# A change to a kernel

A Trainium2 kernel in Tile. Each change is traced through the code before it is run; then its result is given, and at the end why.

## The inputs

The reference program's inputs, by name, type and shape:

~~~text
x: float32 [8, 256, 256]
ctx_1024: float32 [8, 77, 256]
mask_BxSxS2_bk1: bool [8, 256, 77]
L0_attn_w_attn: float32 [256, 768]
L0_attn_b_attn: float32 [768]
L0_attn_w_proj: float32 [256, 256]
L0_attn_b_proj: float32 [256]
L0_xattn_Wq: float32 [256, 1024]
L0_xattn_Wk: float32 [256, 1024]
L0_xattn_Wv: float32 [256, 1024]
L0_xattn_Wo: float32 [1024, 256]
L0_ffn_Wg: float32 [256, 8]
L0_ffn_W1: float32 [8, 256, 1024]
L0_ffn_b1: float32 [8, 1024]
L0_ffn_W2: float32 [8, 1024, 256]
L0_ffn_b2: float32 [8, 256]
L1_attn_W_attn: float32 [768, 256]
L1_attn_b_attn: float32 [768]
L1_attn_W_proj: float32 [256, 256]
L1_attn_b_proj: float32 [256]
L1_xattn_Wq: float32 [16, 256, 64]
L1_xattn_Wk: float32 [16, 256, 64]
L1_xattn_Wv: float32 [16, 256, 64]
L1_xattn_bq: float32 [16, 64]
L1_xattn_bk: float32 [16, 64]
L1_xattn_bv: float32 [16, 64]
L1_xattn_Wo: float32 [1024, 256]
L1_xattn_bo: float32 [256]
L1_ffn_router_w: float32 [8, 256]
L1_ffn_rg: float32 [8, 256, 1024]
L1_ffn_ru: float32 [8, 256, 1024]
L1_ffn_rd: float32 [8, 1024, 256]
L1_ffn_sg: float32 [256, 2048]
L1_ffn_su: float32 [256, 2048]
L1_ffn_sd: float32 [2048, 256]
L2_attn_W_qkv: float32 [768, 256]
L2_attn_proj: float32 [16, 16, 128]
L2_attn_W_out: float32 [256, 256]
L2_attn_b_out: float32 [256]
L2_xattn_q_w: float32 [256, 256]
L2_xattn_q_b: float32 [256]
L2_xattn_kv_w: float32 [512, 256]
L2_xattn_kv_b: float32 [512]
L2_xattn_qn_w: float32 [16]
L2_xattn_qn_b: float32 [16]
L2_xattn_kn_w: float32 [16]
L2_xattn_kn_b: float32 [16]
L2_xattn_out_w: float32 [256, 256]
L2_xattn_out_b: float32 [256]
L2_ffn_router_w: float32 [256, 14]
L2_ffn_rms_w: float32 [14, 256]
L2_ffn_w1: float32 [14, 256, 512]
L2_ffn_w2: float32 [14, 512, 256]
L2_ffn_rms_w_s: float32 [2, 256]
L2_ffn_w1_s: float32 [2, 256, 512]
L2_ffn_w2_s: float32 [2, 512, 256]
L3_attn_rms_w: float32 [256]
L3_attn_in_proj_w: float32 [1288, 256]
L3_attn_conv_w: float32 [768, 4]
L3_attn_conv_b: float32 [768]
L3_attn_dt_bias: float32 [8]
L3_attn_A_log: float32 [8]
L3_attn_Dp: float32 [8]
L3_attn_norm_w: float32 [512]
L3_attn_out_proj_w: float32 [256, 512]
L3_xattn_Wq: float32 [256, 256]
L3_xattn_bq: float32 [256]
L3_xattn_Wk: float32 [256, 256]
L3_xattn_bk: float32 [256]
L3_xattn_Wv: float32 [256, 256]
L3_xattn_bv: float32 [256]
L3_xattn_Wp: float32 [256, 256]
L3_xattn_bp: float32 [256]
L3_ffn_W_exp: float32 [256, 1024]
L3_ffn_b_exp: float32 [1024]
L3_ffn_up_weights: float32 [10, 512, 2, 2]
L3_ffn_up_bias: float32 [1024]
L3_ffn_down_weights: float32 [10, 512, 2, 2]
L3_ffn_W_con: float32 [1024, 256]
L3_ffn_b_con: float32 [256]
L3_ffn_down_bias: float32 [256]
~~~

## The kernel

This version passes the check below. Parts that the changes do not touch are left out, as marked.

~~~python
import math
from contextlib import ExitStack
import concourse.bass as bass
import concourse.tile as tile
from concourse import mybir
from concourse.masks import make_identity
F32 = mybir.dt.float32
BF = mybir.dt.bfloat16
I32 = mybir.dt.int32
U32 = mybir.dt.uint32
U8 = mybir.dt.uint8
AF = mybir.ActivationFunctionType
ALU = mybir.AluOpType
AX = mybir.AxisListType
PSUM = bass.MemoryType.PSUM
DRAM = bass.MemoryType.DRAM
P = 128
NB = 8
S = 256
D = 256
NT = 16
NBLK = 4
H = 16
SC = 77
NC = NB * SC
# ... lines 26 to 47 left out
class Build:
# ... lines 49 to 55 left out
        self.wp = pool("wp", 5)
        self.sm = pool("sm", 4)
# ... lines 58 to 60 left out
        self.X = [None] * NT
# ... lines 62 to 65 left out
    def t(self, pool, shape, tag, dt=F32, bufs=None):
        self.n += 1
        return pool.tile(list(shape), dt, tag=tag, name=f"{tag}_{self.n}", **({} if bufs is None else {"bufs": bufs}))
    def ps(self):
        return self.t(self.psp, [P, 512], "ps")
    def psb(self):
        return self.t(self.psp, [P, 1024], "ps", BF)
    def copy(self, out, in_):
        self.flip ^= 1
        if self.flip:
            self.nc.vector.tensor_copy(out, in_)
        else:
            self.nc.scalar.copy(out, in_)
# ... lines 79 to 84 left out
    def mm(self, out, pairs):
        last = len(pairs) - 1
        for i, (lhsT, rhs) in enumerate(pairs):
            self.nc.tensor.matmul(out, lhsT, rhs, start=(i == 0), stop=(i == last))
    def fm(self, name):
        at, w = FM[name]
# ... lines 91 to 97 left out
    def row(self, name):
        r, at, w = ROWS[name]
        return self.rows(r)[:, at : at + w]
# ... lines 101 to 111 left out
        self.ident = self.t(c, [P, P], "ident")
# ... lines 113 to 115 left out
        self.onesb = self.t(c, [P, P], "onesb", BF)
# ... lines 117 to 146 left out
        ps = self.ps()
# ... lines 148 to 164 left out
        self.X[i] = t
# ... lines 166 to 174 left out
    def xt(self, k, i):
        return self.XT[i // 4][:, k, (i % 4) * P : (i % 4 + 1) * P]
    def xtb(self, k, b):
        return self.XT[b // 2][:, k, (b % 2) * S : (b % 2 + 1) * S]
    def transpose_to(self, out, src, n):
        rows = src.shape[0]
        ps = self.ps()
        for k in range(n):
            self.nc.tensor.transpose(ps[:, k * rows : (k + 1) * rows], src[:, k * P : (k + 1) * P], self.ident[:rows, :rows])
        self.copy(out, ps[:, : n * rows].rearrange("p (k n) -> p k n", k=n))
# ... lines 185 to 203 left out
        self.nc.vector.tensor_reduce(out, in_, AX.X, ALU.max, apply_absolute_value=True)
# ... lines 205 to 208 left out
        self.nc.scalar.activation(out, t, AF.Identity, bias=nc_)
# ... lines 210 to 221 left out
    def quant_w(self, pool, w1, w, wT, n):
        nc = self.nc
        W = self.load_w(w, 2, n * P)
# ... lines 225 to 229 left out
        for at in range(0, n, 4):
# ... lines 231 to 244 left out
        for at in range(0, n, 4):
# ... lines 246 to 258 left out
        ps = self.ps()
# ... lines 260 to 278 left out
    def l0_attn(self):
        nc, a = self.nc, self.a
        h16 = lambda t: t.rearrange("p (h d) -> p h d", d=16)
        with ExitStack() as ctx:
            w1 = ctx.enter_context(self.tc.tile_pool(name="l0a1", bufs=1))
            with self.tc.tile_pool(name="l0aw", bufs=2) as ww:
                W = self.quant_w(ww, w1, a["L0_attn_w_attn"], a["L0_attn_w_attnT"], 6)
                Wp = self.quant_w(ww, w1, a["L0_attn_w_proj"], a["L0_attn_w_projT"], 2)
            w2 = ctx.enter_context(self.tc.tile_pool(name="l0a2", bufs=2))
            w3 = ctx.enter_context(self.tc.tile_pool(name="l0a3", bufs=3))
# ... lines 289 to 311 left out
            def qkv(b):
# ... lines 313 to 385 left out
                kp = pads[0]
# ... lines 387 to 405 left out
            def weights(qd, kd, gp):
                e = [self.t(w2, [P, 8, P * (t + 1)], f"e{t}") for t in range(2)]
                for t in range(2):
                    n = P * (t + 1)
                    z = self.t(w2, [P, 8], "z")
                    for j in range(4):
# ... lines 412 to 414 left out
                        for gi in range(2):
                            hh = 4 * gi + j
# ... lines 417 to 422 left out
            def weigh(e, vd, gp, b):
# ... lines 424 to 457 left out
                po = self.ps()[:, :D].rearrange("p (t h d) -> p t h d", t=2, h=8)
# ... lines 459 to 503 left out
    def cross64(self, pre, bias, mask, row):
        nc, a = self.nc, self.a
        with ExitStack() as ctx:
            w1 = ctx.enter_context(self.tc.tile_pool(name=pre + "1", bufs=1))
            w2 = ctx.enter_context(self.tc.tile_pool(name=pre + "2", bufs=2))
            w3 = ctx.enter_context(self.tc.tile_pool(name=pre + "3", bufs=3))
# ... lines 510 to 512 left out
            Wo = self.load_w(a[pre + "_Wo"], 8, 256)
            kT = self.t(w1, [P, 8, NC], "kT")
# ... lines 515 to 541 left out
            def values(b):
                V = self.t(w2, [SC, 1024], "V")
# ... lines 544 to 554 left out
            def weights(b, qT):
                Pt = []
                for t in range(2):
# ... lines 558 to 561 left out
                    for hf in range(2):
                        two = [self.ps()[:, : 4 * SC].rearrange("p (h s) -> p h s", h=4) for par in range(2)]
# ... lines 564 to 573 left out
                        for par in range(2):
                            psv = two[par]
                            po = pr[:, 8 * hf + par : 8 * hf + 8 : 2, :]
# ... lines 577 to 605 left out
            def outputs(Pt, V, between):
                oT = self.t(w2, [P, 8, S], "oT")
                ahead = [turned(Pt, 0), turned(Pt, 1)]
                for n in range(8):
                    next(between, None)
                    po = self.ps()
# ... lines 612 to 627 left out
            V = values(0)
            for b in range(NB):
                between = queries(b + 1) if b + 1 < NB else iter(())
                oT = outputs(Pt, V, between)
                for _ in between:
                    pass
                if b + 1 < NB:
                    Pt = weights(b + 1, self.q_next)
                    V = values(b + 1)
# ... lines 637 to 676 left out
        ps = self.ps()
# ... lines 678 to 691 left out
        before = self.t(pool, [P, NT + 1, E], "before", BF)
# ... lines 693 to 697 left out
        ps = self.ps()[:, : (NT + 1) * E].rearrange("p (i e) -> p i e", e=E)
# ... lines 699 to 739 left out
        rows = self.t(pool, [P, n_tiles], "rrows", I32)
        nc.vector.tensor_scalar(rows, te, part, None, ALU.add)
        nc.vector.tensor_scalar(first, first, float(SL), None, ALU.mult)
        at = self.t(pool, [P, NT, E], "rat")
# ... lines 744 to 761 left out
        for at in range(0, n, 4 * P):
# ... lines 763 to 797 left out
        more = get(self.t(pool, [P, nb], "more", bufs=4), "_v")
# ... lines 799 to 807 left out
        W1, W2, more = expert
# ... lines 809 to 812 left out
        ps = self.ps()
# ... lines 814 to 834 left out
        ps = self.ps()
# ... lines 836 to 852 left out
    def l0_ffn(self):
        nc, a = self.nc, self.a
        with ExitStack() as ctx:
            w1 = ctx.enter_context(self.tc.tile_pool(name="l0f1", bufs=1))
            w2 = ctx.enter_context(self.tc.tile_pool(name="l0f2", bufs=2))
# ... lines 858 to 864 left out
            nc.scalar.activation(s, s, AF.Exp)
            nc.vector.tensor_scalar(s, s, 1.0, None, ALU.add)
            nc.vector.reciprocal(s, s)
# ... lines 868 to 870 left out
            for i in range(NT):
                ps = self.ps()
                nc.tensor.transpose(ps[:8, :P], comb[:, i, :], self.ident)
                cT = self.t(w2, [8, P], "combT")
                self.copy(cT, ps[:8, :P])
                po = self.ps()
                nc.tensor.matmul(po[:, :D], cT, b2, start=True, stop=True)
                nc.vector.tensor_tensor(acc[i], po[:, :D], self.X[i], ALU.add)
            slots, rows = self.route(w1, hot, 8, 256, N0)
            fetch = lambda j: self.fetch(w2, j, "L0_ffn", rows, 8, 8) if j < N0 else None
            ahead = [fetch(0), fetch(1)]
            for i in range(NT):
                self.scatter(xg, slots, i, self.X[i])
            for j in range(N0):
                self.routed_tile(w2, j, ahead[j % 2], 8, xg, eo, AF.Gelu_apprx_tanh, False, True)
                ahead[j % 2] = fetch(j + 2)
            for i in range(NT):
                self.collect(w2, eo, slots, lambda k, i: v[:, i, k : k + 1], acc, i)
    def expert(self, pool, XT, W1, W2, nf, func, src, acc, comb, e, bias, last, W3=None, between=None):
        nc = self.nc
        for blk in range(NBLK):
            if between is not None:
                between()
            hT = self.t(pool, [P, nf, 512], "hT")
            for f in range(nf):
                ps = self.ps()
                self.mm(ps, [(W1[:, k, f * P : (f + 1) * P], XT[blk][:, k, :]) for k in range(2)])
                nc.scalar.activation(hT[:, f, :], ps, func, **({"bias": bias(f)} if bias else {}))
                if W3 is not None:
# ... lines 900 to 902 left out
            for t in range(4):
# ... lines 904 to 906 left out
                if comb is None:
# ... lines 908 to 914 left out
    def combine(self, pool, hot, vals, E):
        out = []
        for k in range(2):
            o = self.t(pool, [P, NT, E], f"comb{k}")
            self.nc.vector.tensor_tensor(o, hot[k], vals[:, :, k : k + 1].to_broadcast([P, NT, E]), ALU.mult)
            out.append(o)
        self.nc.vector.tensor_tensor(out[0], out[0], out[1], ALU.add)
        return out[0]
    def scores(self, qT, kT, b, t, gp, j):
        nc = self.nc
        n = P * (t + 1)
        ps = self.ps().rearrange("p (g s) -> p g s", g=2)
        r = slice(32 * j, 32 * j + 16)
        for gi in range(2):
            g = 2 * gp + gi
            nc.tensor.matmul(
                ps[:, gi, :n], qT[r, g, b * S + t * P : b * S + (t + 1) * P], kT[r, g, b * S : b * S + n], start=True, stop=False
# ... lines 932 to 934 left out
    def l1_attn(self):
        nc, a = self.nc, self.a
        with ExitStack() as ctx:
            w1 = ctx.enter_context(self.tc.tile_pool(name="l1a1", bufs=1))
            w2 = ctx.enter_context(self.tc.tile_pool(name="l1a2", bufs=2))
# ... lines 940 to 943 left out
            mxps, vps = [], []
            for n in range(2):
                mxps.append([self.t(w1, [P, 4, 4, 32], f"mxp{n}{t}") for t in range(2)])
                for m in mxps[n]:
                    nc.gpsimd.memset(m, 0.0)
                v = self.t(w1, [P, 2, H, 32], f"vp{n}")
                nc.gpsimd.memset(v, 0.0)
                nc.gpsimd.memset(v[:, :, :, 16:17], 1.0)
                vps.append(v)
            rows = [slice(32 * j, 32 * j + 32) for j in range(4)]
            many = lambda m, n: m.unsqueeze(1).to_broadcast([P, n, m.shape[1]])
            later = self.t(w1, [P, 2 * P], "later", BF)
            nc.vector.memset(later[:, :P], 0.0)
            nc.vector.tensor_copy(later[:, P:], self.causb)
            unit = self.t(w1, [P, 2 * P], "unit", BF)
# ... lines 959 to 961 left out
            def project_in(b):
                q = self.t(w2, [P, 4, S], "qT")
                k = self.t(w2, [P, 4, S], "kT")
                for o, off in ((k, 512), (q, 0)):
                    for g in range(0, 4, 2):
                        ps = self.ps().rearrange("p (m s) -> p m s", m=2)
                        for m in range(2):
                            c = off + (g + m) * P
                            self.mm(ps[:, m, :], [(Wqk[:, n, c : c + P], self.xtb(n, b)) for n in range(2)])
                        if off:
                            nc.vector.tensor_tensor(
                                o[:, g : g + 2, :], ps, bk[:, g : g + 2].unsqueeze(2).to_broadcast([P, 2, S]), ALU.add
                            )
                        else:
                            for m in range(2):
                                nc.scalar.activation(o[:, g + m, :], ps[:, m, :], AF.Identity, bias=bq[:, g + m : g + m + 1])
                v = vps[b % 2]
                ps = self.ps()
                for t in range(2):
                    self.mm(ps[:, t * D : (t + 1) * D], [(self.xt(n, 2 * b + t), Wv[:, n, :]) for n in range(2)])
                nc.vector.tensor_tensor(
                    v[:, :, :, :16],
                    ps.rearrange("p (t h d) -> p t h d", t=2, h=H),
                    self.row("l1_bv").rearrange("p (h d) -> p h d", h=H).unsqueeze(1).to_broadcast([P, 2, H, 16]),
                    ALU.add,
                )
                return q, k, v
            def shift(b, q, k):
                q2 = self.t(w2, [P, 4, S], "q2")
                for t in range(2):
                    n = P * (t + 1)
                    mxp = mxps[b % 2][t]
                    for gs in ((0, 1, 2, 3),) if t == 0 else ((0, 1), (2, 3)):
                        ps = mats(gs, n)
                        for j in range(4):
                            nc.tensor.matmul(ps[j], self.identb, many(later[:, 2 * P - n :], len(gs)), start=True, stop=False)
                        for i, g in enumerate(gs):
                            for j, r in enumerate(rows):
                                nc.tensor.matmul(
                                    ps[j][:, i, :], q[r, g, t * P : (t + 1) * P], k[r, g, :n], start=False, stop=(g == gs[-1])
                                )
                        for j in range(4):
                            nc.vector.tensor_reduce(
                                mxp[:, gs[0] : gs[-1] + 1, j, 16], ps[j], AX.X, ALU.max, negate=True
                            )
                    pt = self.ps().rearrange("p (g s) -> p g s", g=4)
                    for g in range(4):
                        nc.tensor.transpose(pt[:, g, :], mxp[:, g].rearrange("p j d -> p (j d)"), self.ident)
                    c = slice(t * P, (t + 1) * P)
                    nc.vector.tensor_tensor(q2[:, :, c], pt, q[:, :, c], ALU.add)
                return q2
            def weights(q2, k):
                e = {}
                for c, gs in ((0, (0, 1)), (0, (2, 3)), (1, (0, 1, 2, 3))):
# ... lines 1016 to 1019 left out
                    for i, g in enumerate(gs):
                        for j, r in enumerate(rows):
                            nc.tensor.matmul(
                                ps[j][:, i, :], k[r, g, c * P : (c + 1) * P], q2[r, g, c * P :], start=False, stop=(g == gs[-1])
                            )
                    o = self.t(w2, [P, 4, len(gs), n], "e", bufs=5)
                    for j in range(4):
                        nc.scalar.activation(o[:, j], ps[j], AF.Exp, scale=0.25)
                    for i, g in enumerate(gs):
                        e[c, g] = o[:, :, i, :]
                return e
            def weigh(b, e, v):
                o = self.t(w2, [P, 4, S], "oT")
                for gp in range(2):
                    ps = self.ps().rearrange("p (g s) -> p g s", g=2)
                    for i in range(2):
                        g = 2 * gp + i
                        for c in range(2):
                            for j, r in enumerate(rows):
                                nc.tensor.matmul(
                                    ps[r, i, c * P :], v[:, c, 4 * g + j, :], e[c, g][:, j, :], start=(c == 0), stop=(c == 1)
                                )
                    self.copy(o[:, 2 * gp : 2 * gp + 2, :], ps)
                self.heads_out(b, o, Wp, "l1_bo", w2)
            q, k, v = project_in(0)
            q2 = shift(0, q, k)
            for b in range(NB):
                e = weights(q2, k)
                prev = (b, e, v)
                if b + 1 < NB:
# ... lines 1050 to 1056 stand in the diff
            for g in range(4):
# ... lines 1058 to 1064 stand in the diff
    def project(self, i, o, W, row, pool):
        oT = self.t(pool, [P, 2, P], "oT2")
        self.transpose_to(oT, o, 2)
        res = self.add_row(i, self.row(row))
        ps = self.ps()
        self.mm(ps[:, :D], [(oT[:, k, :], W[:, k, :]) for k in range(2)])
        self.finish(i, ps[:, :D], res)
    def l1_ffn(self):
        nc, a = self.nc, self.a
        CAP, SLOTS = 320, 2560
        with ExitStack() as ctx:
            w1 = ctx.enter_context(self.tc.tile_pool(name="l1f1", bufs=1))
            w2 = ctx.enter_context(self.tc.tile_pool(name="l1f2", bufs=2))
# ... lines 1078 to 1083 left out
            nc.vector.tensor_tensor(s, s, r.unsqueeze(2).to_broadcast([P, NT, 8]), ALU.mult)
# ... lines 1085 to 1088 left out
            nc.vector.reciprocal(den, den)
            cum, _ = self.rank(w1, hot, 8)
            wk, dst, src = [], [], []
            for k in range(2):
# ... lines 1093 to 1096 left out
                nc.vector.tensor_reduce(slot, m, AX.X, ALU.add)
# ... lines 1098 to 1109 left out
                wk.append(w), dst.append(di), src.append(si)
            for i in range(NT):
                self.scatter(xg, dst, i, self.X[i])
            acc = self.accs(w1)
            for hf in range(2):
                c = slice(hf * 1024, (hf + 1) * 1024)
# ... lines 1116 to 1118 left out
                self.expert(w2, self.XT, Wg, Wd, 8, AF.Silu, acc if hf else self.X, acc, None, 0, None, False, W3=Wu)
            for e in range(8):
# ... lines 1121 to 1131 left out
                for f in range(8):
                    c = slice(f * P, (f + 1) * P)
# ... lines 1134 to 1139 left out
                for at, n in parts:
                    ps = self.ps()
                    self.mm(ps[:n, :D], [(hT[:, f, at : at + n], Wd[:, f, :]) for f in range(8)])
                    y = self.t(w2, [P, D], "y", bufs=3)
                    self.copy(y[:n, :], ps[:n, :D])
                    nc.sync.dma_start(eo[e * CAP + at : e * CAP + at + n, :], y[:n, :])
            for i in range(NT):
                for k in range(2):
                    y = self.t(w2, [P, D], f"gy{k}", bufs=3)
                    nc.gpsimd.indirect_dma_start(
                        out=y[:],
                        out_offset=None,
                        in_=eo[:],
                        in_offset=bass.IndirectOffsetOnAxis(ap=src[k][:, i : i + 1], axis=0),
# ... lines 1154 to 1230 stand in the diff
        bc = lambda t: t[:rows].unsqueeze(2).to_broadcast([rows, n, 16])
        bw = lambda t: t[:rows].unsqueeze(1).to_broadcast([rows, n, 16])
        m = self.t(self.sm, [P, 32], "hm")[:, :n]
        nc.vector.tensor_reduce(m[:rows], q, AX.X, ALU.add)
        nc.vector.tensor_scalar(m[:rows], m[:rows], 1.0 / 16, None, ALU.mult)
        nc.vector.tensor_tensor(q, q, bc(m), ALU.subtract)
        sq = self.t(pool, [P, 512], "sq")[:rows, : n * 16].rearrange("p (n d) -> p n d", d=16)
        nc.scalar.activation(sq, q, AF.Square)
        v = self.t(self.sm, [P, 32], "hv")[:, :n]
        nc.vector.tensor_reduce(v[:rows], sq, AX.X, ALU.add)
        self.rsqrt(v[:rows], v[:rows], 1.0 / 16, 1e-6)
        nc.vector.tensor_tensor(q, q, bc(v), ALU.mult)
        nc.gpsimd.tensor_tensor(q, q, bw(wb[:, 0:16]), ALU.mult)
        nc.gpsimd.tensor_tensor(q, q, bw(wb[:, 16:32]), ALU.add)
    def l2_xattn(self):
        nc, a = self.nc, self.a
        with ExitStack() as ctx:
            w1 = ctx.enter_context(self.tc.tile_pool(name="l2x1", bufs=1))
            w2 = ctx.enter_context(self.tc.tile_pool(name="l2x2", bufs=2))
            W = self.load_w(a["L2_xattn_W"], 2, 1024)
# ... lines 1251 to 1257 stand in the diff
                nc.gpsimd.memset(z, 0.0)
            for z in kpad + vps:
                nc.gpsimd.memset(z[:, :, 16:17], 1.0)
            rows = [slice(32 * j, 32 * j + 32) for j in range(4)]
            kT = self.t(w1, [P, 4, NC], "kT")
            for n, at in enumerate(range(0, NC, P)):
# ... lines 1264 to 1275 stand in the diff
                ps = self.ps()
                self.mm(ps[:SC, :D], [(self.cT[:, k, b * SC : (b + 1) * SC], W[:, k, 512:768]) for k in range(2)])
                nc.vector.tensor_tensor(
                    v[:SC, :, :16],
                    ps[:SC, :D].rearrange("p (h d) -> p h d", h=H),
                    self.row("l2x_kvb")[:SC, D:].rearrange("p (h d) -> p h d", h=H),
                    ALU.add,
                )
                q = self.t(w2, [P, 2, D], "q")
                ps = self.ps()
                for t in range(2):
                    self.mm(ps[:, t * D : (t + 1) * D], [(self.xt(k, 2 * b + t), W[:, k, :256]) for k in range(2)])
                nc.vector.tensor_tensor(
                    q,
                    ps.rearrange("p (t n) -> p t n", t=2),
                    self.row("l2x_qb").unsqueeze(1).to_broadcast([P, 2, D]),
                    ALU.add,
                )
                self.head_norm(w2, q.rearrange("p t (h d) -> p (t h) d", d=16), 32, self.row("l2x_qn"))
                qp = qpad[b % 3]
                qh = q.rearrange("p t (h d u) -> p t h d u", h=H, u=2)
                ev, od = qh[:, :, :, :, 0], qh[:, :, :, :, 1]
                cs = lambda n: rope[:, :, n, :].unsqueeze(2).to_broadcast([P, 2, H, 8])
                for c, (x, y, op) in enumerate(((0, 1, ALU.subtract), (1, 0, ALU.add))):
                    u1 = self.t(w2, [P, 2, H, 8], "u1")
                    u2 = self.t(w2, [P, 2, H, 8], "u2")
                    eng = nc.vector if c else nc.gpsimd
                    eng.tensor_tensor(u1, ev, cs(x), ALU.mult)
# ... lines 1304 to 1317 stand in the diff
                            nc.tensor.matmul(
# ... lines 1319 to 1328 stand in the diff
                e = []
                for gp in range(2):
                    ps = [self.ps()[:SC].rearrange("p (g s) -> p g s", g=2) for j in range(4)]
                    for i in range(2):
                        for j, r in enumerate(rows):
                            g = 2 * gp + i
                            nc.tensor.matmul(
                                ps[j][:, i, :], kT[r, g, b * SC : (b + 1) * SC], q2[r, g, :], start=True, stop=True
                            )
                    o = self.t(w2, [SC, 4, 2, S], "e", bufs=3)
                    for j in range(4):
                        nc.scalar.activation(o[:, j], ps[j], AF.Exp, scale=0.25)
                    e.append(o)
                return e
            def weigh(b, e, v):
                o = self.t(w2, [P, 4, S], "oT")
                for gp in range(2):
                    ps = self.ps().rearrange("p (g s) -> p g s", g=2)
                    for i in range(2):
                        for j, r in enumerate(rows):
                            h = 4 * (2 * gp + i) + j
                            nc.tensor.matmul(ps[r, i, :], v[:SC, h, :], e[gp][:, j, i, :], start=True, stop=True)
                    self.copy(o[:, 2 * gp : 2 * gp + 2, :], ps)
                self.heads_out(b, o, W[:, :, 768:1024], "l2x_ob", w2)
            ahead = [queries(0), queries(1)]
            q2 = shift(0, ahead[0][0])
            for b in range(NB):
                e, v = weights(b, q2), ahead[0][1]
                ahead.pop(0)
# ... lines 1358 to 1365 stand in the diff
        out = []
        for i in range(NT):
            if i % 4 == 0:
                out.append(self.t(pool, [P, 2, 512], f"xr{i // 4}"))
            x = self.t(self.tmp, [P, D], "xb")
            self.nc.gpsimd.tensor_scalar(x, self.X[i], r[:, i : i + 1], 1.0, ALU.mult, ALU.mult)
            if each is not None:
                each(i, x)
            self.transpose_to(out[-1][:, :, (i % 4) * P : (i % 4 + 1) * P], x, 2)
        return out
    def l2_ffn(self):
        nc, a = self.nc, self.a
        self.l3_hold()
        with ExitStack() as ctx:
            w1 = ctx.enter_context(self.tc.tile_pool(name="l2f1", bufs=1))
# ... lines 1381 to 1389 left out
            nc.vector.reciprocal(den, den)
            nc.vector.tensor_tensor(v[:, :, 0:2], v[:, :, 0:2], den.to_broadcast([P, NT, 2]), ALU.mult)
# ... lines 1392 to 1394 left out
            with ExitStack() as inner:
                w3 = inner.enter_context(self.tc.tile_pool(name="l2fs", bufs=1))
                w4 = inner.enter_context(self.tc.tile_pool(name="l2fh", bufs=2))
                xr = self.normed_xT(w3, 1.1920929e-07, lambda i, x: self.scatter(xg, slots, i, x))
                for n in range(2):
                    t = self.t(self.wp, [P, 2048], "w")
# ... lines 1401 to 1407 left out
                    self.expert(
                        w4, xr, W1, W2, 4, AF.Silu, acc if n else self.X, acc, None, 0, None, False,
                        between=lambda: next(prep, None),
                    )
            w2 = ctx.enter_context(self.tc.tile_pool(name="l2f2", bufs=2))
            fetch = lambda j: self.fetch(w2, j, "L2_ffn", rows, 4, 2) if j < N2 else None
            ahead = [fetch(0), fetch(1)]
            for j in range(N2):
                next(prep, None)
                self.routed_tile(w2, j, ahead[j % 2], 4, xg, eo, AF.Silu, True, False)
                ahead[j % 2] = fetch(j + 2)
# ... lines 1419 to 1422 left out
    def l3_attn(self):
        nc, a = self.nc, self.a
        with ExitStack() as ctx:
            w1 = ctx.enter_context(self.tc.tile_pool(name="l3a1", bufs=1))
            w2 = ctx.enter_context(self.tc.tile_pool(name="l3a2", bufs=2))
            w3 = ctx.enter_context(self.tc.tile_pool(name="l3a3", bufs=3))
# ... lines 1429 to 1431 left out
            Wo = self.load_w(a["L3_attn_Wo"], 4, 256)
            Wt = self.t(w1, [P, 2, 8], "Wt")
            nc.sync.dma_start(Wt, Wi[:, 1280:].rearrange("(k p) n -> p k n", p=P))
            for w, name, n in ((Wz, "l3_rw", 2), (Wx, "l3_rw", 2), (Wt, "l3_rw", 2), (Wo, "l3_nw", 4)):
# ... lines 1436 to 1445 left out
            maskb = self.t(w1, [P, 3, P], "maskb", BF)
# ... lines 1447 to 1449 left out
            bt = lambda t: t.unsqueeze(1).to_broadcast([P, NT, 8])
# ... lines 1451 to 1455 left out
            nc.vector.tensor_tensor(z, ps, bt(self.row("l3_dtb")), ALU.add)
            nc.scalar.activation(u, z, AF.Abs)
            nc.scalar.activation(u, u, AF.Exp, scale=-1.0)
            nc.vector.tensor_scalar(s2, u, 2.0, None, ALU.add)
            nc.vector.reciprocal(s2, s2)
# ... lines 1461 to 1469 left out
            nc.scalar.activation(na, self.row("l3_al"), AF.Exp)
# ... lines 1471 to 1482 left out
            for b in range(NB):
                xp = self.t(w2, [P, 6, S + 3], "xpad")
                nc.gpsimd.memset(xp[:, :, 0:3], 0.0)
                for c in range(0, 6, 2):
# ... lines 1487 to 1495 left out
                    self.copy(xp[:, c : c + 2, 3:], ps.rearrange("p (m s) -> p m s", m=2))
# ... lines 1497 to 1508 left out
                for t in range(2):
# ... lines 1510 to 1513 left out
                    zs.append(o)
                xd = self.t(w2, [P, 2, 8, 64], "xd")
                xs = self.t(w1, [P, 2, 8, 64], "xs")
                for t in range(2):
                    ps = self.ps()
                    for c in range(4):
                        nc.tensor.transpose(ps[:, c * P : (c + 1) * P], cv[:, c, t * P : (t + 1) * P], self.ident)
                    pv = ps.rearrange("p (h d) -> p h d", h=8)
                    bc = lambda v: v.unsqueeze(2).to_broadcast([P, 8, 64])
                    nc.vector.tensor_tensor(xd[:, t], pv, bc(dt[:, 2 * b + t, :]), ALU.mult)
                    nc.vector.tensor_tensor(xs[:, t], pv, bc(self.row("l3_dp")), ALU.mult)
# ... lines 1525 to 1528 left out
                self.copy(G, ps[:, :384])
                py = [self.ps() for t in range(2)]
                for h in range(8):
                    ps = self.ps()
                    col = lambda t: ad[:, 2 * b + t, h : h + 1].to_broadcast([P, P])
# ... lines 1534 to 1536 left out
                    E = self.t(w3, [P, 384], "E")
                    for t, c in ((0, slice(0, S)), (1, slice(S, 384))):
                        nc.scalar.activation(E[:, c], ps[:, c], AF.Exp, bias=ncs[:, 2 * b + t, h : h + 1])
                    nc.vector.tensor_tensor(E, E, G, ALU.mult)
                    hs = slice(h * 64, (h + 1) * 64)
                    self.mm(py[0][:, hs], [(E[:, :P], xd[:, 0, h, :])])
                    self.mm(py[1][:, hs], [(E[:, P:S], xd[:, 0, h, :]), (E[:, S:], xd[:, 1, h, :])])
                for t in range(2):
# ... lines 1545 to 1549 left out
                    r2 = self.t(self.sm, [P, 1], "r2")
# ... lines 1551 to 1555 left out
                    nc.gpsimd.tensor_tensor(x2, self.X[i], self.X[i], ALU.add)
                    ps = self.ps()
                    self.mm(ps[:, :D], [(yT[:, k, :], Wo[:, k, :]) for k in range(4)])
# ... lines 1559 to 1563 left out
        rows = q.shape[0]
# ... lines 1565 to 1573 left out
    def l3_xattn(self):
        nc, a = self.nc, self.a
        with ExitStack() as ctx:
            w1 = ctx.enter_context(self.tc.tile_pool(name="l3x1", bufs=1))
            w2 = ctx.enter_context(self.tc.tile_pool(name="l3x2", bufs=2))
            W = self.load_w(a["L3_xattn_W"], 2, 1024)
# ... lines 1580 to 1585 left out
            for b in range(NB):
                kv = self.t(w2, [P, 513], "kv")
# ... lines 1588 to 1604 left out
                nc.vector.tensor_tensor(
                    q,
                    ps.rearrange("p (t n) -> p t n", t=2),
                    self.row("l3x_bq").unsqueeze(1).to_broadcast([P, 2, D]),
# ... lines 1609 to 1611 left out
                for t in range(2):
# ... lines 1613 to 1617 left out
                    z = self.t(self.sm, [P, 2, 8], "z")
                    nc.vector.reciprocal(z, ps[:, :, P:])
                    o = self.t(w2, [P, D], "o")
                    for g in range(2):
                        nc.vector.tensor_tensor(
                            o[:, g * P : (g + 1) * P].rearrange("p (h d) -> p h d", h=8),
                            ps[:, g, :P].rearrange("p (h d) -> p h d", h=8),
                            z[:, g, :].unsqueeze(2).to_broadcast([P, 8, 16]),
# ... lines 1626 to 1628 left out
                    self.project(2 * b + t, o, W[:, :, 768:1024], "l3x_bp", w2)
    def l3_hold(self):
        if self.l3w is not None:
# ... lines 1632 to 1637 left out
    def l3_prep(self, pool):
# ... lines 1639 to 1668 left out
        ps = self.ps()
        for f in range(8):
            nc.tensor.transpose(ps[:, f : f + 1], ub[0:1, f * P : (f + 1) * P], self.ident[0:1, 0:1])
        nc.vector.tensor_tensor(bu, ps[:, :8], self.fm("l3f_ub"), ALU.add)
        for f in range(0, 8, 2):
            ps = self.ps()
            for m in range(2):
                for k in range(2):
                    nc.tensor.transpose(
                        ps[:, m * D + k * P : m * D + (k + 1) * P], dn[:, k, (f + m) * P : (f + m + 1) * P], self.ident
                    )
            self.copy(wd[:, f : f + 2, :], ps.rearrange("p (m n) -> p m n", m=2))
    def l3_ffn(self):
        nc = self.nc
        new = self.l3_hold()
        with ExitStack() as ctx:
            w1 = ctx.enter_context(self.tc.tile_pool(name="l3f1", bufs=1))
            w2 = ctx.enter_context(self.tc.tile_pool(name="l3f2", bufs=2))
# ... lines 1687 to 1690 left out
            bias = self.t(w1, [P, D], "bias")
            nc.vector.tensor_tensor(bias, self.row("l3f_bc"), self.row("l3f_bd"), ALU.add)
            acc = self.accs(w1)
            for i in range(NT):
                nc.gpsimd.tensor_tensor(acc[i], self.X[i], bias, ALU.add)
            self.expert(w2, self.XT, up, wd, 8, AF.Gelu, acc, acc, None, 0, lambda f: bu[:, f : f + 1], True)
    def store(self, out):
        o = out.rearrange("b (t p) d -> (b t) p d", p=P)
        for i in range(NT):
            self.nc.sync.dma_start(o[i], self.X[i])
LAYERS = ("l0_attn", "l0_xattn", "l0_ffn", "l1_attn", "l1_xattn", "l1_ffn", "l2_attn", "l2_xattn", "l2_ffn", "l3_attn", "l3_xattn", "l3_ffn")
def build(tc, a, out, layers=LAYERS):
    with ExitStack() as ctx:
        g = Build(tc, a, ctx)
        g.setup()
        g.load_x()
        for l in layers:
            if l == "l0_xattn":
                g.cross64("L0_xattn", False, None, None)
            elif l == "l1_xattn":
                g.cross64("L1_xattn", True, a["mask"], g.row("l1x_bo"))
# ... lines 1712 to 1714 left out
def layout(inp):
    import numpy as np
    g = {k: np.asarray(v) for k, v in inp.items()}
    T = lambda w: np.ascontiguousarray(w.T)
    cols = lambda v: np.ascontiguousarray(v.reshape(-1, P).T)
    def pad16(w):
        o = np.zeros(w.shape[:-1] + (16, 32), w.dtype)
        o[..., :16] = w.reshape(w.shape[:-1] + (16, 16))
        return o.reshape(w.shape[:-1] + (512,))
    fm = np.zeros((P, NFM), np.float32)
    def put(name, v):
        at, w = FM[name]
        assert v.shape == (P, w), (name, v.shape)
# ... lines 1728 to 1736 left out
    for n in "qkv":
        put(f"l1x_b{n}", cols(g[f"L1_xattn_b{n}"].reshape(-1)))
    put("l2f_rw", cols(g["L2_ffn_rms_w_s"].reshape(-1)))
    put("l3_rw", cols(g["L3_attn_rms_w"]))
    put("l3_nw", cols(g["L3_attn_norm_w"]))
    put("l3_cw", np.ascontiguousarray(g["L3_attn_conv_w"].reshape(6, P, 4).transpose(1, 0, 2).reshape(P, 24)))
    put("l3_cb", cols(g["L3_attn_conv_b"]))
    put("l3f_ub", cols(g["L3_ffn_up_bias"]))
    rows = np.zeros((NROW, ROWW), np.float32)
    def putr(name, v):
        r, at, w = ROWS[name]
# ... lines 1748 to 1753 left out
    putr("l2_bo", g["L2_attn_b_out"])
    putr("l2x_qb", g["L2_xattn_q_b"])
    putr("l2x_kvb", g["L2_xattn_kv_b"])
    putr("l2x_ob", g["L2_xattn_out_b"])
    putr("l2x_qn", np.concatenate([g["L2_xattn_qn_w"], g["L2_xattn_qn_b"]]))
    putr("l2x_kn", np.concatenate([g["L2_xattn_kn_w"], g["L2_xattn_kn_b"]]))
# ... lines 1760 to 1765 left out
    putr("l3x_bkv", np.concatenate([g["L3_xattn_bk"], g["L3_xattn_bv"]]))
    putr("l3x_bp", g["L3_xattn_bp"])
    inv = np.float32(1.0) / np.float32(10000.0) ** (np.arange(0, 16, 2, dtype=np.float32) / np.float32(16))
    ang = np.arange(S, dtype=np.float32)[:, None] * inv[None, :]
    rope = np.stack([np.cos(ang), np.sin(ang)], 1).astype(np.float32)
    o = {
        "x": g["x"],
        "ctxT": T(g["ctx_1024"].reshape(NC, D)),
# ... lines 1774 to 1785 left out
    for n in ("q", "k", "v"):
        o[f"L1_xattn_W{n}"] = np.ascontiguousarray(g[f"L1_xattn_W{n}"].transpose(1, 0, 2).reshape(D, 1024))
    def table(*ws):
        part = lambda w: w.reshape(w.shape[0], -1, P, w.shape[-1]).transpose(0, 2, 1, 3).reshape(w.shape[0] * P, -1)
        return np.ascontiguousarray(np.concatenate([part(w) for w in ws], 1))
    o["L0_ffn_W1t"] = table(g["L0_ffn_W1"])
    o["L0_ffn_W2t"] = table(g["L0_ffn_W2"])
    o["L0_ffn_v"] = table(g["L0_ffn_b1"][:, :, None])
    o["L2_ffn_Wt"] = table(g["L2_ffn_w1"], g["L2_ffn_w2"])
    o["L2_ffn_v"] = table(g["L2_ffn_rms_w"][:, :, None])
    o["L0_attn_w_attnT"] = T(g["L0_attn_w_attn"])
    o["L0_attn_w_projT"] = T(g["L0_attn_w_proj"])
    w = T(g["L1_attn_W_attn"])
    o["L1_attn_Wqk"] = np.concatenate([pad16(w[:, :256]), pad16(w[:, 256:512])], 1)
    o["L1_attn_Wv"] = np.ascontiguousarray(w[:, 512:])
# ... lines 1801 to 1810 stand in the diff
    o["L3_attn_Wo"] = T(g["L3_attn_out_proj_w"])
    o["L3_xattn_W"] = np.concatenate([T(g[f"L3_xattn_W{n}"]) for n in "qkvp"], 1)
    o["L3_ffn_WcT"] = T(g["L3_ffn_W_con"])
    o["L3_ffn_b_exp"] = g["L3_ffn_b_exp"].reshape(1, 1024)
    o["L3_ffn_up"] = np.ascontiguousarray(g["L3_ffn_up_weights"].transpose(0, 2, 3, 1).reshape(10, 4 * 512))
    o["L3_ffn_dn"] = np.ascontiguousarray(g["L3_ffn_down_weights"].transpose(0, 2, 3, 1).reshape(10, 4 * 512))
    return o
def kernel(**inputs):
    import concourse.bacc as bacc
    import numpy as np
    from concourse.bass_utils import run_bass_kernel_spmd
    arrays = {f"in_{n}": np.ascontiguousarray(v) for n, v in layout(inputs).items()}
    nc = bacc.Bacc("TRN2", target_bir_lowering=False, num_devices=1)
    a = {
        n[3:]: nc.dram_tensor(n, v.shape, mybir.dt.from_np(v.dtype), kind="ExternalInput").ap()
        for n, v in arrays.items()
    }
    out = nc.dram_tensor("out_dram", (NB, S, D), F32, kind="ExternalOutput").ap()
# ... lines 1829 to 1832 left out
~~~

## The check

Each version is built for the chip and then run in the instruction-level simulator with its race detector on. The run must end, and the outputs must be finite and agree with the reference within bounds. A version can fail by a data race, a semaphore race, a deadlock, NaN or inf, wrong values, a read of memory that it has not written, or a refusal by the build. The simulator fills memory that was never written with NaN and refuses most reads of bytes that still belong to an earlier tile. Tile gives a tile its slot at its first write; tiles of one tag take their slots in the order in which the code first writes them, while other ready work may be reordered; a deadlock over slots is found when the kernel is built. The race detector takes semaphore waits and drains, with what follows from them, as order. Queue order serves between TensorE's matmuls and transposes, except in the row-tile case below; on another engine it does not order a compute instruction's write after an earlier compute instruction's read, whatever the distance. It also counts as data races, when nothing orders them, two engines on one PSUM bank and 32-partition quadrant, reads included; two matmuls from different row tiles of one tiling mode into one bank and quadrant; and two Pool instructions in which different Q7 cores both read or both write the same 16 partitions, the cores being counted from each operand's start partition. A wait on an engine's compute instruction covers its earlier compute instructions. Most reads of SBUF or PSUM bytes last written under another tensor's name are refused, padding included.

## Change 1, to the kernel above

~~~diff
--- before.py
+++ after.py
@@ -1050,7 +1050,7 @@
                     q, k, v = project_in(b + 1)
                     q2 = shift(b + 1, q, k)
                 weigh(*prev)
-    def heads_out(self, b, oT, W, row, pool):
+    def heads_out(self, b, oT, W, row, pool, eps=None):
         nc = self.nc
         for t in range(2):
             ps = self.ps()
@@ -1058,7 +1058,11 @@
                 nc.tensor.transpose(ps[:, g * P : (g + 1) * P], oT[:, g, t * P : (t + 1) * P], self.ident)
             ph = ps.rearrange("p (h d) -> p h d", h=H)
             rz = self.t(self.sm, [P, H], "rz")
-            nc.vector.reciprocal(rz, ph[:, :, 16])
+            if eps is None:
+                nc.vector.reciprocal(rz, ph[:, :, 16])
+            else:
+                nc.vector.tensor_scalar(rz, ph[:, :, 16], eps, None, ALU.add)
+                nc.vector.reciprocal(rz, rz)
             o = self.t(pool, [P, H, 16], "o")
             nc.vector.tensor_tensor(o, ph[:, :, :16], rz.unsqueeze(2).to_broadcast([P, H, 16]), ALU.mult)
             self.project(2 * b + t, o.rearrange("p h d -> p (h d)"), W, row, pool)
@@ -1154,77 +1158,106 @@
                     )
                     nc.vector.scalar_tensor_tensor(acc[i], y, wk[k][:, i : i + 1], acc[i], ALU.mult, ALU.add)
                 self.layernorm(i, acc[i])
-    def elu1(self, pool, out, ps, shape):
-        nc = self.nc
-        m = self.t(pool, shape, "elu")
-        nc.scalar.activation(m, ps, AF.Relu, scale=-1.0)
-        nc.scalar.activation(m, m, AF.Exp, scale=-1.0)
-        nc.vector.scalar_tensor_tensor(out, ps, 0.0, m, ALU.max, ALU.add)
     def l2_attn(self):
         nc, a = self.nc, self.a
         with ExitStack() as ctx:
+            w1 = ctx.enter_context(self.tc.tile_pool(name="l2a1", bufs=1))
             w2 = ctx.enter_context(self.tc.tile_pool(name="l2a2", bufs=2))
-            w3 = ctx.enter_context(self.tc.tile_pool(name="l2a3", bufs=4))
             W = self.load_w(a["L2_attn_W"], 2, 768)
-            pj = self.t(self.wp, [P, 2048], "w").rearrange("p (g h f) -> p g h f", g=2, h=8)
-            nc.sync.dma_start(pj.rearrange("p g h f -> p g (h f)"), a["L2_attn_pj"].rearrange("g p n -> p g n"))
+            pj = self.t(w1, [P, 2, 2, P], "pj")
+            nc.sync.dma_start(pj, a["L2_attn_pj"])
             Wo = self.load_w(a["L2_attn_Wo"], 2, 256)
+            vps = []
+            for n in range(2):
+                v = self.t(w1, [P, 2, H, 32], f"vp{n}")
+                nc.gpsimd.memset(v, 0.0)
+                nc.gpsimd.memset(v[:, :, :, 16:17], 1.0)
+                vps.append(v)
+            neg1 = self.t(w1, [P, 1], "neg1")
+            nc.vector.memset(neg1, -1.0)
+            ones = self.t(w1, [P, 512], "ones", BF)
+            nc.vector.memset(ones, 0.0)
+            nc.vector.memset(ones[0:1, :], 1.0)
+            rows = [slice(32 * j, 32 * j + 32) for j in range(4)]
+            place = lambda h: (h // 8, (h % 8) // 2, h % 2)
+            def project_in(b):
+                qk = []
+                for n in range(2):
+                    ps = self.ps().rearrange("p (m s) -> p m s", m=2)
+                    for m in range(2):
+                        c = (2 * n + m) * P
+                        self.mm(ps[:, m, :], [(W[:, k, c : c + P], self.xtb(k, b)) for k in range(2)])
+                    o = self.t(w2, [P, 2, S], "qk"[n])
+                    self.copy(o, ps)
+                    qk.append(o)
+                v = vps[b % 2]
+                ps = self.ps()
+                for t in range(2):
+                    self.mm(ps[:, t * D : (t + 1) * D], [(self.xt(k, 2 * b + t), W[:, k, 512:768]) for k in range(2)])
+                self.copy(v[:, :, :, :16], ps.rearrange("p (t h d) -> p t h d", t=2, h=H))
+                return qk[0], qk[1], v
+            def features(two):
+                ps = [self.ps().rearrange("p (i n) -> p i n", i=2) for j in range(4)]
+                for j in range(4):
+                    nc.tensor.matmul(
+                        ps[j].rearrange("p i n -> p (i n)"), self.onesb, ones, start=True, stop=False
+                    )
+                for i in range(2):
+                    for j, r in enumerate(rows):
+                        lhsT, rhs = two(i, r)
+                        nc.tensor.matmul(ps[j][:, i, :], lhsT, rhs, start=False, stop=(i == 1))
+                f = self.t(w2, [P, 4, 2, S], "f", bufs=4)
+                for j in range(4):
+                    nc.scalar.activation(f[:, j], ps[j], AF.Exp, bias=neg1)
+                    nc.vector.scalar_tensor_tensor(f[:, j], ps[j], 1.0, f[:, j], ALU.max, ALU.min)
+                return f
+            def keys(kT):
+                return [
+                    features(lambda g, r: (kT[r, g, t * P : (t + 1) * P], pj[r, g].rearrange("p u f -> p (u f)")))
+                    for t in range(2)
+                ]
+            def sums(kp, v):
+                ps = self.ps().rearrange("p (g f) -> p g f", g=4)
+                for h0 in range(0, H, 4):
+                    for t in range(2):
+                        for n, r in enumerate(rows):
+                            g, j, u = place(h0 + n)
+                            nc.tensor.matmul(
+                                ps[r, h0 // 4, :], v[:, t, h0 + n, :], kp[t][:, j, g, u * P : (u + 1) * P],
+                                start=(t == 0), stop=(t == 1),
+                            )
+                o = self.t(w2, [P, 4, P], "kvT")
+                self.copy(o, ps)
+                return o
+            def turn(kvT):
+                kv = self.t(w2, [P, H, 32], "kv")
+                self.transpose_to(
+                    kv.rearrange("p (g j) d -> p g (j d)", g=4), kvT.rearrange("p g f -> p (g f)"), 4
+                )
+                return kv
+            def weigh(qp, kv):
+                o = self.t(w2, [P, 4, S], "oT")
+                for gp in range(2):
+                    ps = self.ps().rearrange("p (g s) -> p g s", g=2)
+                    for i in range(2):
+                        for n, r in enumerate(rows):
+                            h = 4 * (2 * gp + i) + n
+                            g, j, u = place(h)
+                            nc.tensor.matmul(ps[r, i, :], kv[:, h, :], qp[g][:, j, u, :], start=True, stop=True)
+                    self.copy(o[:, 2 * gp : 2 * gp + 2, :], ps)
+                return o
+            q, k, v = project_in(0)
+            kp = keys(k)
             for b in range(NB):
-                qk = self.t(w2, [P, 4, S], "qk")
-                for n in range(0, 4, 2):
-                    ps = self.ps()
-                    for m in range(2):
-                        self.mm(
-                            ps[:, m * S : (m + 1) * S],
-                            [(W[:, k, (n + m) * P : (n + m + 1) * P], self.xtb(k, b)) for k in range(2)],
-                        )
-                    self.copy(qk[:, n : n + 2, :], ps.rearrange("p (m s) -> p m s", m=2))
-                v = self.t(w2, [P, 2, H, 17], "v")
-                nc.gpsimd.memset(v[:, :, :, 16:17], 1.0)
-                for t in range(2):
-                    ps = self.ps()
-                    self.mm(ps[:, :D], [(self.xt(k, 2 * b + t), W[:, k, 512:768]) for k in range(2)])
-                    self.copy(v[:, t, :, :16], ps[:, :D].rearrange("p (h d) -> p h d", h=H))
-                kv = self.t(w2, [P, H, 17], "kv")
-                for hq in range(4):
-                    g, h0 = hq // 2, 4 * (hq % 2)
-                    kp = []
-                    for t in range(2):
-                        ps = self.ps()
-                        self.mm(
-                            ps,
-                            [(qk[:, 2 + g, t * P : (t + 1) * P], pj[:, g, h0 : h0 + 4, :].rearrange("p h f -> p (h f)"))],
-                        )
-                        o = self.t(w3, [P, 512], "kp")
-                        self.elu1(w3, o, ps, [P, 512])
-                        kp.append(o)
-                    ps = self.ps()[:, : 4 * 17].rearrange("p (h d) -> p h d", h=4)
-                    for hh in range(4):
-                        self.mm(
-                            ps[:, hh, :],
-                            [(kp[t][:, hh * P : (hh + 1) * P], v[:, t, 4 * hq + hh, :]) for t in range(2)],
-                        )
-                    self.copy(kv[:, 4 * hq : 4 * hq + 4, :], ps)
-                po = [self.ps()[:, : H * 17].rearrange("p (h d) -> p h d", h=H) for t in range(2)]
-                for hp in range(8):
-                    g = hp // 4
-                    ps = self.ps()
-                    for m in range(2):
-                        self.mm(ps[:, m * S : (m + 1) * S], [(pj[:, g, (2 * hp + m) % 8, :], qk[:, g, :])])
-                    qp = self.t(w3, [P, 512], "kp")
-                    self.elu1(w3, qp, ps, [P, 512])
-                    for m in range(2):
-                        h = 2 * hp + m
-                        for t in range(2):
-                            c = m * S + t * P
-                            self.mm(po[t][:, h, :], [(qp[:, c : c + P], kv[:, h, :])])
-                for t in range(2):
-                    z = self.t(self.sm, [P, H], "z")
-                    nc.vector.tensor_scalar(z, po[t][:, :, 16], 1e-8, None, ALU.add)
-                    nc.vector.reciprocal(z, z)
-                    o = self.t(w2, [P, H, 16], f"o{t}")
-                    nc.vector.tensor_tensor(o, po[t][:, :, :16], z.unsqueeze(2).to_broadcast([P, H, 16]), ALU.mult)
-                    self.project(2 * b + t, o.rearrange("p h d -> p (h d)"), Wo, "l2_bo", w2)
+                kvT = sums(kp, v)
+                qp = [features(lambda u, r: (pj[r, g, u, :], q[r, g, :])) for g in range(2)]
+                kv = turn(kvT)
+                if b + 1 < NB:
+                    q, k, v = project_in(b + 1)
+                o = weigh(qp, kv)
+                if b + 1 < NB:
+                    kp = keys(k)
+                self.heads_out(b, o, Wo, "l2_bo", w2, 1e-8)
     def head_norm(self, pool, q, n, wb):
         nc = self.nc
         rows = q.shape[0]
@@ -1251,7 +1284,7 @@
             rope = self.t(w1, [P, 2, 2, 8], "rope")
             nc.sync.dma_start(rope, a["rope"].rearrange("(t p) c d -> p t c d", p=P))
             qpad = [self.t(w1, [P, 2, H, 32], f"qpad{n}") for n in range(3)]
-            kpad = [self.t(w1, [P, H, 32], f"kpad{n}") for n in range(2)]
+            kpad = [self.t(w1, [P, H, 32], f"kpad{n}") for n in range(3)]
             mxps = [self.t(w1, [P, 4, 4, 32], f"mxp{n}") for n in range(2)]
             vps = [self.t(w1, [P, H, 32], f"vp{n}") for n in range(3)]
             for z in qpad + kpad + mxps + vps:
@@ -1264,12 +1297,11 @@
                 m = min(P, NC - at)
                 ps = self.ps()
                 self.mm(ps[:m, :D], [(self.cT[:, k, at : at + m], W[:, k, 256:512]) for k in range(2)])
-                kv = self.t(w2, [P, D], "kk")
-                nc.vector.tensor_tensor(kv[:m], ps[:m, :D], self.row("l2x_kvb")[:m, :D], ALU.add)
-                kh = kv[:m].rearrange("p (h d) -> p h d", h=H)
+                kp = kpad[n % 3]
+                kh = kp[:m, :, :16]
+                hd = lambda v: v.rearrange("p (h d) -> p h d", h=H)
+                nc.vector.tensor_tensor(kh, hd(ps[:m, :D]), hd(self.row("l2x_kvb")[:m, :D]), ALU.add)
                 self.head_norm(w2, kh, H, self.row("l2x_kn"))
-                kp = kpad[n % 2]
-                nc.gpsimd.tensor_copy(kp[:m, :, :16], kh)
                 self.transpose_to(kT[:, :, at : at + m], kp[:m].rearrange("p h d -> p (h d)"), 4)
             def queries(b):
                 v = vps[b % 3]
@@ -1304,14 +1336,13 @@
                     eng.tensor_tensor(u2, od, cs(y), ALU.mult)
                     eng.tensor_tensor(qp[:, :, :, c:16:2], u1, u2, op)
                 return qp, v
-            def shift(b, qp):
+            def shift(b, qp, between=None):
                 qT = self.t(w2, [P, 4, S], "qT")
                 q2 = self.t(w2, [P, 4, S], "q2")
                 for t in range(2):
                     self.transpose_to(qT[:, :, t * P : (t + 1) * P], qp[:, t].rearrange("p h d -> p (h d)"), 4)
-                for t in range(2):
-                    c = slice(t * P, (t + 1) * P)
-                    mxp = mxps[t]
+                tiles = [slice(t * P, (t + 1) * P) for t in range(2)]
+                for t, c in enumerate(tiles):
                     ps = [self.ps()[:, : 4 * SC].rearrange("p (g s) -> p g s", g=4) for j in range(4)]
                     for g in range(4):
                         for j, r in enumerate(rows):
@@ -1319,10 +1350,13 @@
                                 ps[j][:, g, :], qT[r, g, c], kT[r, g, b * SC : (b + 1) * SC], start=True, stop=True
                             )
                     for j in range(4):
-                        nc.vector.tensor_reduce(mxp[:, :, j, 16], ps[j], AX.X, ALU.max, negate=True)
+                        nc.vector.tensor_reduce(mxps[t][:, :, j, 16], ps[j], AX.X, ALU.max, negate=True)
+                if between is not None:
+                    between()
+                for t, c in enumerate(tiles):
                     pt = self.ps().rearrange("p (g s) -> p g s", g=4)
                     for g in range(4):
-                        nc.tensor.transpose(pt[:, g, :], mxp[:, g].rearrange("p j d -> p (j d)"), self.ident)
+                        nc.tensor.transpose(pt[:, g, :], mxps[t][:, g].rearrange("p j d -> p (j d)"), self.ident)
                     nc.vector.tensor_tensor(q2[:, :, c], pt, qT[:, :, c], ALU.add)
                 return q2
             def weights(b, q2):
@@ -1358,8 +1392,9 @@
                 if b + 2 < NB:
                     ahead.append(queries(b + 2))
                 if b + 1 < NB:
-                    q2 = shift(b + 1, ahead[0][0])
-                weigh(b, e, v)
+                    q2 = shift(b + 1, ahead[0][0], lambda: weigh(b, e, v))
+                else:
+                    weigh(b, e, v)
     def normed_xT(self, pool, eps, each=None):
         r = self.t(pool, [P, NT], "rms")
         self.rsqrt(r, self.meansq(pool), 1.0 / D, eps)
@@ -1801,10 +1836,10 @@
     o["L1_attn_Wp"] = T(g["L1_attn_W_proj"])
     o["L1_ffn_rw"] = T(g["L1_ffn_router_w"])
     o["L2_attn_W"] = T(g["L2_attn_W_qkv"])
-    pj = np.zeros((2, 8, 16, 8, 128), np.float32)
+    pj = np.zeros((4, 2, 16, 2, 2, 128), np.float32)
     for h in range(H):
-        pj[h // 8, h % 8, :, h % 8, :] = g["L2_attn_proj"][h]
-    o["L2_attn_pj"] = pj.reshape(2, P, 8 * 128)
+        pj[h % 8 // 2, h % 2, :, h // 8, h % 2, :] = g["L2_attn_proj"][h]
+    o["L2_attn_pj"] = pj.reshape(P, 2, 2, 128)
     o["L2_attn_Wo"] = T(g["L2_attn_W_out"])
     o["L2_xattn_W"] = np.concatenate([T(g["L2_xattn_q_w"]), T(g["L2_xattn_kv_w"]), T(g["L2_xattn_out_w"])], 1)
     o["L3_attn_Wi"] = T(g["L3_attn_in_proj_w"])
~~~

### Trace

1. Hunks in order.
- `heads_out`: new `eps`; VectorE adds it to PSUM column 16 into `rz`, then an in-place reciprocal.
- `l2_attn` rewritten: `elu1` and pool `l2a3` removed; new pool `l2a1` with `pj` [128,2,2,128], `vp0/1`, `neg1`, `ones` (bf16); tags `q`, `k`, `f` (bufs 4), `kvT`, `kv`, `oT`; PSUM tag `ps`; pipelined loop.
- `l2_xattn`: `kpad` 2 to 3; bias add and `head_norm` work inside `kpad`; GpSimd copy removed.
- `shift`: second loop split off, `between` called in the gap.
- Loop: `weigh(b, e, v)` passed as `between`.
- `layout`: new packing of `pj`.

2. Does `pj` match the q and k rows? `project_in` gives `q[:, m, :]` from weight columns (2n+m)·128, so partition p of chunk g is head 8g + p//16, dimension p%16. Row tile j (partitions 32j to 32j+31) holds heads 8g+2j and 8g+2j+1. The host array has axes (j, u', d, g, u, f) and is filled at `pj[h % 8 // 2, h % 2, :, h // 8, h % 2, :]`, so partition 32j+16u'+d is nonzero only where u' = u. `place(h)` returns (h//8, (h%8)//2, h%2); h = 11 gives (1, 1, 1), partitions 48 to 63 of chunk 1. The DMA shapes are both [128,2,2,128].

3. Feature arithmetic. The seed matmul is `onesb` [128,128] against `ones` [128,512], row 0 all ones, other rows zero. The memset of `onesb` is left out. With value 1.0 the bank holds 1 everywhere, then x+1 after accumulation. `Exp` with `bias=neg1` gives exp(x); `scalar_tensor_tensor` gives min(max(x+1, 1), exp(x)). For x = 2: min(3, 7.39) = 3. For x = −1: min(1, 0.37) = 0.37. This equals elu(x)+1. An infinite exp would need x above about 88. One PSUM tensor input only, so the VectorE operand rule holds.

4. Written-bits in `features`. `start=True` over 512 columns and 128 partitions clears and sets the whole bank; both later matmuls have `start=False` and add into columns 0–255 and 256–511. In `keys`, lhsT `kT[r, g, ...]` is [32,128], rhs [32,256]; in the query call lhsT `pj[r, g, u, :]` is [32,128], rhs `q[r, g, :]` [32,256]. Both operands start at partition 32j. Each row tile j owns its bank `ps[j]`. The seed is a full-array matmul, a different tiling mode, so the check's cross-row-tile rule, which speaks of one tiling mode, is not met. The same pattern stands in `shift` of `l1_attn` (`self.identb` seed, `start=False` row tiles), and the deciding fact remains the separate banks.

5. ScalarE and VectorE both read `ps[j]`. Is that a bank conflict? The VectorE instruction reads `f[:, j]`, which the activation writes, so it waits for the activation to finish. The activation for j+1 touches another bank. The in-place write of `f[:, j]` follows the same wait.

6. `sums`: written-bits. Output `ps[r, h0 // 4, :]` is 32 partitions by 128 columns, lhsT `v[:, t, h, :]` [128,32]. For h0 = 0: t = 0 starts four quadrants, t = 1 adds. For h0 = 4: `start=True` clears the bits of the quadrant again. The Trainium skill, "PSUM — Partial Sum Buffer", states that this clears bits and keeps data, and that groups in different quadrants are independent. Group h0 = 0 is finished by then. All matmuls use 128 rows, one row tile. After h0 = 12 all 512 columns on 128 partitions are written. `kp[t][:, j, g, u*P:(u+1)*P]` matches index i = g of `keys`.

7. `turn`: source column block k is g; its transpose has partition f and column 32n+d, stored at head 4g+n of `kv`, which agrees with h0+n. Column 16 holds the key sum through the ones column of `v`; columns 17 to 31 are products with the memset zeros, hence written. `weigh` writes `ps[r, i, :]` from `kv[:, h, :]` [128,32] and `qp[g][:, j, u, :]` [128,256], with index i = u in the query call. `heads_out` then sees head 4g+n at columns 32n, column 16 the denominator, plus 1e-8 as in the old code.

8. Slots of tag `f`, four. Write order: kp0 (2), qp0 (2), kp1 (2), qp1 (2). kp1 needs kp0's slots, released by `sums(kp0)`, traced earlier. qp1 needs qp0's, released by `weigh` of b = 0, which precedes it and depends on `kv` only. At b = 7 no `keys` call follows. No cycle forms. Tags `q`, `k` (bufs 2): q(b+2) waits on the features of b, long issued. `vps[b % 2]`: written for b+1 after `sums` of b−1 read it; Tile orders the write after that read. The lambdas are called inside `features` at once, so `g`, `t`, `q` hold current values.

9. PSUM slots. The `bufs` of `psp` is left out; the unchanged `weights` of `l2_xattn` holds four banks at once, as `features` does. Each set is drained by ScalarE and VectorE with no further PSUM tile, provided the `f` slot is free, which step 8 traces to earlier work.

10. SBUF per partition. `l2a1`: 2048 + 8192 + 1024 + a padded `neg1`, about 11.3 KiB. `l2a2`: q 4, k 4, `f` 4×8 = 32, `kvT` 4, `kv` 4, `oT` 8, `o` 2, `oT2` 2, giving 60 KiB. Total about 71 KiB against roughly 37 KiB before. The standing pools are left out, so no total can be formed. As a scale, `l1a2` holds `e` at 5×8 = 40 KiB, plus qT, kT, q2, oT at 8 KiB each and `l1a1` over 16 KiB, above 88 KiB, which exceeds the new need.

11. `kpad` in place. NC = 616 gives chunks of 128 four times and 104; n % 3 runs 0, 1, 2, 0, 1. `kh` is [m,16,16] with step 32, and `head_norm` touches columns 0 to 15 only; column 16 stays 1, the rest 0. For m = 104, `kp[:m]` alone is transposed. The GpSimd operands `q` and `wb[:rows]` both start at partition 0, so cores keep their partitions. The removed copy's waits are replaced by dependencies on `kpad` itself. Growth is 2 KiB.

12. `shift` with `between`. Both reduces into `mxps[0]` and `mxps[1]` now precede the transposes; the tiles are distinct. `weigh(b, e, v)` reads `e` and `vps[b % 3]`, while `queries(b + 2)` writes `vps[(b + 2) % 3]`. `heads_out` changes `X` and `XT` of batch b only; q for b+1 and b+2 was traced earlier. `q2` is first written after `weigh`, and its slot was freed by `weights(b − 1)`. The `l1_attn` call of `heads_out` keeps `eps=None`.

13. Weighing. No fault follows from the printed lines. The riskiest new access is the VectorE read of `ps[j]` beside the ScalarE read, closed by its input `f[:, j]`. Residual risks are the SBUF total and the unseen value of `onesb`. The version should pass.

Verdict before the run: it passes the check (chance of passing: 72 in 100).

### Result

The version passed the check. It also gave the right result on a Trainium2 chip.

## Why change 1 passed

A near version failed with a data race:

~~~text
PsumBankConflict: PSUM bank conflict (core 0): PE WRITE(ps_5472_19982) and the earlier PE WRITE(ps_5472_19982) both use PSUM bank 7, partitions 0-31, and nothing orders them: the earlier instruction is PE instruction #10120 and engine PE is only synchronized with PE instructions through #10112. PSUM collision: two Tensor Engine matmuls from different row tiles (stationary operands at SBUF partitions 0 and 32, tiling mode 32x128) write the same PSUM bank quadrant (partitions 0-127 and 0-127) without ordering. The PE array runs different row tiles of one tiling mode concurrently; on trn2 this is NRT error 1004 (PSUM_COLLISION) at 4 or more fp32 columns per matmul and silently wrong sums at 1-2 [cut]
~~~

From that version to this one:

~~~diff
--- before.py
+++ after.py
@@ -1176,6 +1176,7 @@
             neg1 = self.t(w1, [P, 1], "neg1")
             nc.vector.memset(neg1, -1.0)
-            ones = self.t(w1, [1, 512], "ones", BF)
-            nc.vector.memset(ones, 1.0)
+            ones = self.t(w1, [P, 512], "ones", BF)
+            nc.vector.memset(ones, 0.0)
+            nc.vector.memset(ones[0:1, :], 1.0)
             rows = [slice(32 * j, 32 * j + 32) for j in range(4)]
             place = lambda h: (h // 8, (h % 8) // 2, h % 2)
@@ -1200,5 +1201,5 @@
                 for j in range(4):
                     nc.tensor.matmul(
-                        ps[j].rearrange("p i n -> p (i n)"), self.onesb[0:1, :], ones, start=True, stop=False
+                        ps[j].rearrange("p i n -> p (i n)"), self.onesb, ones, start=True, stop=False
                     )
                 for i in range(2):
~~~

The easiest place to break was the seed matmul in `features`, which shares each bank `ps[j]` with a later 32-row matmul at partition 32j. The deciding rule is in the message and in the Trainium skill, "PSUM — Partial Sum Buffer": two matmuls from different row tiles of one tiling mode may not write one bank and quadrant unordered. Message and skill agree.

In the near version the seed was `self.onesb[0:1, :]` against a `[1, 512]` `ones`. One contraction row at partition 0 falls in the 32x128 mode that the message names. The next write to `ps[1]` has its stationary operand at partition 32 (`kT[r, g, ...]` or `pj[r, g, u, :]`). Of the writes to one tile in the lines that differ, only this pair fits the report, "partitions 0 and 32", both writing partitions 0-127; the message names the tile only as `ps_5472_19982`.

Here the seed uses all 128 rows of `self.onesb` against `ones` [P, 512], so it runs in full-array mode and queue order serves. `nc.vector.memset(ones, 0.0)` followed by the row-0 memset keeps the sum at one term per column, and every row is written. After the seed, each bank receives matmuls from row tile j only. The chip run gave the right result.

The trace in hindsight. Step 4 decided it: the seed is full-array, a different tiling mode from the 32-row matmuls. Its closing words are false: "the deciding fact remains the separate banks". The near version had the same four separate banks and failed; the 128-row seed decides. Step 8 says that `weigh` of b = 0 "depends on `kv` only"; it also reads `qp`, which is written before it, so the order still holds. In step 12 "its slot was freed" holds, since with two slots `q2` of b+1 reuses that of b−1. Step 11's "Growth is 2 KiB" leaves out the removed tag `kk`, two slots of 1 KiB, so the net growth is nil. In step 10 "about 11.3 KiB" is slightly high: 2048 + 8192 + 1024 bytes are 11.0 KiB, and `neg1` adds little. The other sums recount: 60 KiB, about 71 KiB in total, and 88 KiB for the scale. Steps 3, 9 and 10 rested on left-out lines. The pass settles those doubts: the value of `onesb`, the PSUM slots and the SBUF space.

To carry over. When a matmul seeds a PSUM bank that 32-row matmuls then accumulate into, check the seed's contraction rows, output partitions and start partition: a seed of one row in the tiling mode of those matmuls (here 32x128) is itself a row tile and, unordered, collides with any other row tile of that mode writing that bank and quadrant.
